# A change to a kernel

A Trainium2 kernel in raw Bass. Each change is traced through the code before it is run; then its result is given, and at the end why.

## The inputs

From the reference program:

~~~python
kernel_name = 'mk_metaformer_d1_conv_nhwc256_r4_46091d'
~~~

The reference program's inputs, by name, type and shape:

~~~text
x: float32 [16, 56, 56, 64]
L0_conv_W_qkv: float32 [64, 192]
L0_conv_W_proj: float32 [64, 64]
L0_conv_b_proj: float32 [64]
L0_conv_W_k: float32 [64, 64]
L0_conv_W_gt: float32 [64, 64]
L0_ffn_gate_w: float32 [64, 8]
L0_ffn_gate_b: float32 [8]
L0_ffn_w1: float32 [8, 64, 256]
L0_ffn_b1: float32 [8, 256]
L0_ffn_w2: float32 [8, 256, 64]
L0_ffn_b2: float32 [8, 64]
~~~

## The kernel

This version passes the check below. Parts that the changes do not touch are left out, as marked.

~~~python
from contextlib import ExitStack
import concourse.bass as bass
from concourse import mybir
F32 = mybir.dt.float32
BF16 = mybir.dt.bfloat16
I32 = mybir.dt.int32
U32 = mybir.dt.uint32
ALU = mybir.AluOpType
ACT = mybir.ActivationFunctionType
AX = mybir.AxisListType.X
B, N, C = 16, 3136, 64
TP = 112
# ... lines 13 to 16 left out
ND = KEEP // 2
NS = ND // TP
NU = ND - R_MERGE
MN = NU + ND
H, HD = 8, C // 8
TOPK = MN // 8
SCALE = float(HD) ** -0.5
QP, QT = 122, 9
MP = QP * QT
SC = MP // 3
E, F = 8, 256
CAP = -(-5 * B * N // (4 * E))
XP, XG = 98, 4
# ... lines 30 to 32 left out
WIN = 8
# ... lines 34 to 37 left out
FMAX = 3.4028234e38
assert NT * TP == N and NS * TP == ND and MP == MN + 1 and NG * XP * XG == CAP
class Chain:
    def __init__(self, eng, sem):
        self.eng, self.sem, self.n = eng, sem, 0
    def then(self, ins):
        self.n += 1
        ins.then_inc(self.sem, 1)
        self.eng.wait_ge(self.sem, self.n)
    def after(self, ins, behind):
        self.n += 1
        ins.then_inc(self.sem, 1)
        if self.n > behind:
            self.eng.wait_ge(self.sem, self.n - behind)
    def all(self):
        if self.n:
            self.eng.wait_ge(self.sem, self.n)
    def clear(self):
        self.eng.sem_clear(self.sem)
        self.n = 0
def apart(eng, k):
    eng.sem_inc(k.passed, 1)
def tensors(nc, ctx):
    def sb(name, shape, dt=F32):
        return ctx.enter_context(nc.sbuf_tensor(name, shape, dt))
# ... lines 63 to 69 left out
def constants(nc, k, d):
    with ExitStack() as ctx:
        sb, ps, sem = tensors(nc, ctx)
# ... lines 73 to 76 left out
        raw = sb("wk_raw", [C, C])
# ... lines 78 to 106 left out
        def _(pe):
            pe.wait_ge(loaded, 16 * 9)
            pe.wait_ge(made, 4)
            pe.transpose(ptr[:, :], raw[:, :], k.ident[0:C, 0:C]).then_inc(turned, 1)
        @block.gpsimd
        def _(pool):
            pool.wait_ge(k.started, 1)
            pool.memset(k.pad[:, :], 1.0).then_inc(made, 1)
# ... lines 115 to 135 left out
            pool.iota(k.slot[:, :, :], pattern=[[0, QT], [1, 2 * WIN]], base=1, channel_multiplier=0, **kw).then_inc(made, 1)
# ... lines 137 to 140 left out
            pool.affine_select(out=k.pad[:, QT - 1:QT], in_=k.pad[:, QT - 1:QT], compare_op=ALU.not_equal,
                               fill=0.0, base=-(QP - 1), pattern=[[0, 1]], channel_multiplier=1).then_inc(made, 1)
            pool.wait_ge(made, 17)
BEHIND = [0, 1, 8, 10, 11, 12, 13, 14, 15, 16]
MARKS = 4
def rank(nc, k, d):
    with ExitStack() as ctx:
        sb, ps, sem = tensors(nc, ctx)
# ... lines 149 to 151 left out
        s1, mean, vs, ve, sd, r0, nt_, rs, sc = (small[:, i, :] for i in range(9))
# ... lines 153 to 164 left out
        ahead = sb("r_ahead", [1, NT])
# ... lines 166 to 191 left out
        def _(sp):
# ... lines 193 to 195 left out
            def body(i, u, first, more):
# ... lines 197 to 201 left out
                sp.dma_start(d.pr[bass.ds(b * NT, NT), :], prT[:, :]).then_inc(prob_stored, 16)
                sp.wait_ge(prob_stored, 16 * b + 16)
                row = d.pr[bass.ds(b * NT, NT), :].rearrange("(a j) p -> a (j p)", a=1)
                sp.dma_start(bcs[u][:, :], row.partition_broadcast(TP)).then_inc(prob_in, 16)
# ... lines 206 to 214 left out
        def _(pe):
            def sums(b, u):
                pe.wait_ge(normed, b + 1)
                for j in range(NT):
                    mm = pe.matmul(pc[0:C, 0:1], xls[u][:, j, :], k.ones[0:TP, 0:1], start=j == 0, stop=j == NT - 1)
                mm.then_inc(summed, 1)
# ... lines 221 to 230 left out
            def spread_max(b, u):
                pe.wait_ge(max_one, b + 1)
                pe.matmul(pc[0:TP, 2:3], k.ones[0:1, 0:TP], col[0:1, 3:4], start=True, stop=True).then_inc(max_all, 1)
            def add_up(b, u):
                pe.wait_ge(sum_one, b + 1)
                pe.matmul(pc[0:TP, 3:4], k.ones[0:TP, 0:TP], col[0:TP, 4:5], start=True, stop=True).then_inc(sum_all, 1)
# ... lines 237 to 240 left out
            def body(i, u, first, more):
# ... lines 242 to 245 left out
                for j in range(NT):
                    if j < NT - 1:
                        pe.wait_ge(compared, (NT - 1) * b + j + 1)
                        apart(pe, k)
                        for m in range(j + 1, NT):
                            mm = pe.matmul(pk[:, m:m + 1], greater[j % MARKS][:, m * TP:(m + 1) * TP], minus[:, :],
                                           start=False, stop=m == NT - 1 and j == NT - 2)
                        mm.then_inc(added, 1)
# ... lines 254 to 274 left out
        def _(dve):
# ... lines 276 to 279 left out
            def centre(b, u):
# ... lines 281 to 283 left out
                dve.tensor_tensor(xc[:, :, :], xt[:, :, :], mean.unsqueeze(2).to_broadcast([TP, NT, C]),
                                  ALU.subtract).then_inc(centred, 1)
# ... lines 286 to 298 left out
            def repeat_gate(b, u):
                dve.wait_ge(gated, b + 1)
                dve.tensor_scalar(gtb[:, :], k.ones[0:C, 0:TP], pc[0:C, 1:2], SCALE, ALU.mult, ALU.mult).then_inc(gtb_made, 1)
            def score(b, u):
                dve.wait_ge(weighted, b + 1)
                dve.wait_ge(normed, b + 1)
                link.then(dve.tensor_tensor(sq[:, :, :], xls[u][:, :, :], pw[:, :].unsqueeze(1).to_broadcast([TP, NT, C]), ALU.mult))
                link.then(dve.tensor_reduce(sc, sq[:, :, :], AX, ALU.add))
                dve.tensor_reduce(col[0:TP, 2:3], sc, AX, ALU.max).then_inc(maxed, 1)
            def largest(b, u):
                dve.wait_ge(max_turned, b + 1)
                dve.tensor_reduce(col[0:1, 3:4], pc[0:1, 16:16 + TP], AX, ALU.max).then_inc(max_one, 1)
            def exponentials(b, u):
# ... lines 312 to 325 left out
                dve.tensor_reduce(col[0:TP, 4:5], e, AX, ALU.add).then_inc(sum_one, 1)
# ... lines 327 to 334 left out
            def body(i, u, first, more):
# ... lines 336 to 338 left out
                for j in range(NT):
                    at, to = j * TP, (j + 1) * TP
# ... lines 341 to 359 left out
                dve.sem_inc(taken, 1)
# ... lines 361 to 369 left out
def count_ahead(dve, link, k, values, own, cnt, junk, tiles):
    n = tiles * TP
    for j in range(tiles):
        at, to = j * TP, (j + 1) * TP
# ... lines 374 to 378 left out
        link.after(dve.scalar_tensor_tensor(out=junk[2][:, 0:TP], in0=values[:, at:to], scalar=own[:, j:j + 1],
                                            in1=k.lower[:, :], op0=ALU.is_equal, op1=ALU.mult,
                                            accum_out=cnt[:, 2, j:j + 1]), 1)
# ... lines 382 to 388 left out
def merge(nc, k, d):
    with ExitStack() as ctx:
        sb, ps, sem = tensors(nc, ctx)
# ... lines 392 to 398 left out
        top = sb("m_top", [TP, NS, WIN])
# ... lines 400 to 436 left out
        def _(sp):
# ... lines 438 to 440 left out
            sp.sem_inc(left, 1)
            def body(b, more):
                sp.wait_ge(mx_out, b + 1)
                sp.dma_start(d.mx[bass.ds(b * NS, NS), :], mxT[:, :]).then_inc(mx_stored, 16)
                sp.wait_ge(mx_stored, 16 * b + 16)
                row = d.mx[bass.ds(b * NS, NS), :].rearrange("(a j) p -> a (j p)", a=1)
                sp.dma_start(bc[:, :], row.partition_broadcast(TP)).then_inc(mx_in, 16)
# ... lines 448 to 460 left out
                sp.sem_inc(left, 1)
# ... lines 462 to 465 left out
        def _(pe):
            pe.wait_ge(ready, 1)
            def guess(b):
                for t in range(QT):
                    mm = pe.matmul(pa[0][0:C, 0, 0:C], qkt[:, 1, t, :], qkt[:, 1, t, :], start=t == 0, stop=t == QT - 1)
                for t in range(QT):
                    mm = pe.matmul(pa[0][0:C, 1, 0:1], qkt[:, 1, t, :], k.ones[0:QP, 0:1], start=t == 0, stop=t == QT - 1)
                mm.then_inc(gram, 1)
                pe.wait_ge(bdiag, b + 1)
                for t in range(QT):
                    mm = pe.matmul(pa[1][0:QP, t // 5, (t % 5) * (C + H):(t % 5 + 1) * (C + H)],
                                   qkT[:, 0, t * QP:(t + 1) * QP], gbd[:, :], start=True, stop=True)
                mm.then_inc(guessed, 1)
            def body(b, first):
                pe.wait_ge(rows_in, 16 * b + 16)
                for i in range(NS):
                    g, j = split(i)
                    mm = pe.transpose(pa[0][:, g, j * TP:(j + 1) * TP], sd[:, i, :], k.ident[0:TP, 0:TP])
                mm.then_inc(rows_turned, 1)
                pe.wait_ge(rows_T, 2 * b + 2)
                apart(pe, k)
                for i in range(NS):
                    for h in range(2):
                        mm = pe.matmul(pa[1 + 2 * h][0:TP, 0, i * C:(i + 1) * C],
                                       sdT[h * C:(h + 1) * C, i * TP:(i + 1) * TP], k.wk[h * C:(h + 1) * C, :],
                                       start=True, stop=True)
                        mm.then_inc(k_made, 1)
                pe.wait_ge(metric, b + 1)
                apart(pe, k)
                for h in range(2):
                    for i in range(NS):
                        g, j = split(i)
                        mm = pe.transpose(pa[2 * h][0:C, g, j * TP:(j + 1) * TP], kq[:, i, h * C:(h + 1) * C],
                                          k.ident[0:TP, 0:TP])
                    mm.then_inc(a_turned, 1)
                pe.wait_ge(a_out, 2 * b + 2)
                pe.wait_ge(b_out, 2 * b + 2)
                for i in range(NS):
                    if i >= 2:
                        pe.wait_ge(sim_out, NS * b + i - 1)
                    for g in range(2):
                        mm = pe.matmul(pa[i % 2 * 2][0:TP, g, 0:ND // 2], aT[:, i * TP:(i + 1) * TP],
                                       bT[:, g * (ND // 2):(g + 1) * (ND // 2)], start=True, stop=True)
                    mm.then_inc(simmed, 1)
# ... lines 510 to 515 left out
                for t in range(NS):
                    for i in range(NS):
                        mm = pe.matmul(pa[0][0:TP, 0, t * (C + 1):(t + 1) * (C + 1)], om[:, i, t * TP:(t + 1) * TP],
                                       src1[:, i, :], start=i == 0, stop=i == NS - 1)
                mm.then_inc(segmented, 1)
                for i in range(NS):
                    mm = pe.matmul(pa[3][0:C, 0, 0:NU], sd[:, i, 0:C], um[:, i, :], start=i == 0, stop=i == NS - 1)
                mm.then_inc(unmerged, 1)
                pe.wait_ge(merged, b + 1)
                apart(pe, k)
                for i in range(NS):
                    g, j = split(i)
                    mm = pe.transpose(pa[2][0:C, g, j * TP:(j + 1) * TP], seg[:, i, 0:C], k.ident[0:TP, 0:TP])
                mm.then_inc(m_turned, 1)
# ... lines 530 to 548 left out
        def _(act):
# ... lines 550 to 552 left out
            def body(b, first):
# ... lines 554 to 581 left out
                act.activation(xmT[:, ND:MN], pa[3][0:C, 0, 0:NU], ACT.Copy).then_inc(xm_out, 1)
# ... lines 583 to 601 left out
        def _(pool):
            with pool.Fori(0, B) as b:
# ... lines 604 to 610 left out
                pool.tensor_tensor(rest[:, :, :], qkT[:, :, :], qkp[0][:, :, :], ALU.subtract).then_inc(cut, 1)
# ... lines 612 to 615 left out
                pool.tensor_tensor(rest[:, :, :], rest[:, :, :], qkp[1][:, :, :], ALU.subtract).then_inc(cut, 1)
# ... lines 617 to 623 left out
        def _(dve):
# ... lines 625 to 632 left out
            def estimate(b):
                dve.wait_ge(guessed, b + 1)
                for g, (t0, t1) in enumerate(((0, 5), (5, QT))):
                    r = pa[1][0:QP, g, 0:(t1 - t0) * (C + H)].rearrange("p (t c) -> p t c", c=C + H)
                    dve.tensor_tensor(prod[:, t0:t1, :], r[:, :, 0:C], qkt[:, 0, t0:t1, :], ALU.mult)
                    last = dve.tensor_scalar(st[:, 3, t0:t1, :], r[:, :, C:C + H], 1.0 / MN, None, ALU.mult)
# ... lines 639 to 648 left out
                dve.tensor_copy(k.stat[:, bass.ds(b * H, H), 0, :], st[:, 0, :, :].rearrange("p t h -> p h t"))
                dve.tensor_scalar(k.stat[:, bass.ds(b * H, H), 1, :], st[:, 2, :, :].rearrange("p t h -> p h t"),
                                  -0.5 * SLOPE, None, ALU.mult).then_inc(free, 1)
            def body(b, first):
                dve.wait_ge(k_sq, b + 1)
                dve.tensor_reduce(nrm[:, 0, :], kq[:, :, :].rearrange("p i (h c) -> p (i h) c", h=2), AX,
# ... lines 655 to 660 left out
                for i in range(NS):
                    dve.wait_ge(sim_out, NS * b + i + 1)
                    apart(dve, k)
                    link.then(dve.max(top[:, i, :], sim[i % 2][:, :]))
                    dve.max_index(ati[:, i, :], top[:, i, :], sim[i % 2][:, :]).then_inc(sim_used, 1)
                mx, at, rho, mg, rp, g0, g1, c1, rc = (small[:, i, :] for i in range(9))
                dve.tensor_copy(mx, top[:, :, 0]).then_inc(maxed, 1)
                dve.wait_ge(sim_used, NS * b + NS)
                link.then(dve.tensor_copy(at, ati[:, :, 0]))
# ... lines 670 to 677 left out
                link.then(dve.tensor_scalar(mg, rho, float(R_MERGE), None, ALU.is_lt))
                link.then(dve.tensor_scalar(rp, rho, float(R_MERGE), None, ALU.subtract))
                for i in range(NS):
                    dve.tensor_scalar(om[:, i, :], k.iota[0:TP, :], at[:, i:i + 1], mg[:, i:i + 1], ALU.is_equal, ALU.mult)
                    last = dve.tensor_scalar(um[:, i, :], k.iota[0:TP, 0:NU], rp[:, i:i + 1], None, ALU.is_equal)
                last.then_inc(onehot, 1)
                link.then(dve.tensor_scalar(g0, rho, float(ND - R_MERGE), None, ALU.add))
                link.then(dve.tensor_tensor(g1, at, g0, ALU.subtract))
                link.then(dve.tensor_tensor(g1, g1, mg, ALU.mult))
                link.then(dve.scalar_tensor_tensor(out=g1, in0=g0, scalar=k.goff[0:TP, :], in1=g1, op0=ALU.add, op1=ALU.add))
                dve.tensor_copy(k.gidx[:, bass.ds(b * NS, NS)], g1)
                link.then(dve.tensor_scalar(k.goff[:, :], k.goff[:, :], float(MP), None, ALU.add))
# ... lines 690 to 698 left out
                apart(dve, k)
                link.clear()
# ... lines 701 to 704 left out
            link.clear()
HEADS = B * H
HP = PARTS * HD
SUMK = PARTS * HP
AUG = SUMK + 2
CHUNKS = 3
CT = QT // CHUNKS
CW = CT * QP
VC = 32
NV = HD + 1
# ... lines 715 to 721 stand in the diff
FIRST_TILES = 5
COUNTS = 3
STEP = (0.9, 0.5)
# ... lines 725 to 731 stand in the diff
        sb, ps, sem = tensors(nc, ctx)
        qs, ks = ([sb(f"a_{x}{p}", [SUMK, MP], BF16) for p in range(2)] for x in ("q", "k"))
        qt, kt = ([sb(f"a_{x}{p}", [AUG, MP], BF16) for p in range(2)] for x in ("qt", "kt"))
        vh = [sb(f"a_v{p}", [QP, QT, VC]) for p in range(2)]
        sc = [sb(f"a_s{p}", [QP, QT, MN]) for p in range(2)]
# ... lines 737 to 743 stand in the diff
        weigh = sb("a_weigh", [QP, QP], BF16)
        aim = sb("a_aim", [QP, QT])
        te = [sb(f"a_te{p}", [QP, QT]) for p in range(2)]
        moved = sb("a_moved", [QP, QT])
        sums = [sb(f"a_sums{r}", [QP, QT]) for r in range(COUNTS - 1)]
        last_sums = [sb(f"a_last_sums{p}", [QP, QT]) for p in range(2)]
        peaks = sb("a_peaks", [QP, 2, QT])
        peak = sb("a_peak", [QP, QT])
        cut = sb("a_cut", [QT, 2, QP], BF16)
        near = sb("a_near", [QP, QT, QUARTERS, WIN])
        rest = sb("a_rest", [QP, QT, QUARTERS * WIN])
# ... lines 755 to 772 stand in the diff
        s_in, t_in = ([sem(f"a_{x}{p}") for p in range(2)] for x in ("s_in", "t_in"))
        block = ctx.enter_context(nc.Block())
        def wait(eng, s, value):
            if not isinstance(value, int) or value > 0:
                eng.wait_ge(s, value)
        def steps(eng, step):
            def alone(s):
# ... lines 780 to 789 stand in the diff
        @block.sync
        def _(sp):
            def operands(h, q_, k_, signal):
                for i in range(PARTS):
                    sp.dma_start(k_[i * HP:(i + 1) * HP, :], d.kT[bass.ds(h * HP, HP), :]).then_inc(signal, 16)
                    part = d.qT[bass.ds(h * HP + i * HD, HD), :].unsqueeze(0).to_broadcast([PARTS, HD, MP])
                    sp.dma_start(q_[i * HP:(i + 1) * HP, :], part).then_inc(signal, 16)
            def step(s, p, old, last, late, now, ahead):
                if not isinstance(s, int) or s + 2 < HEADS:
                    wait(sp, scored, 2 * QT * (s + 1))
                    operands(s + 2, qs[p], ks[p], s_in[p])
                if now:
                    wait(sp, peak_cut, s + 1)
                    dst = d.peak[bass.ds(2 * s, 2), :].rearrange("m (t q) -> t m q", q=QP)
# ... lines 804 to 810 stand in the diff
                if old and p == 0:
                    wait(sp, normed, s - 2)
                    pair = s // 2 - 2
                    cols = H // 2
                    dst = d.o[bass.ds((pair // cols) * MP, MP), bass.ds((pair % cols) * 2 * HD, 2 * HD)]
                    sp.dma_start(dst.rearrange("(t p) c -> p t c", p=QP), osb[:, :, :]).then_inc(o_stored, 16)
            sp.wait_ge(k.started, 2)
            operands(0, qs[0], ks[0], s_in[0])
            steps(sp, step)
# ... lines 820 to 826 stand in the diff
                wait(pe, evacuated, 2 * n - 1)
# ... lines 828 to 833 stand in the diff
                if t == 0 and late:
                    wait(pe, flagged, 2 * s)
                apart(pe, k)
                pe.matmul(psS[0:QP, HALF:2 * HALF], q_, ks[o][:, HALF:2 * HALF], start=True, stop=True)
                pe.matmul(psS[0:QP, 2 * HALF:MN], q_, ks[o][:, 2 * HALF:MN], start=True, stop=True).then_inc(scored, 1)
            def fill(h, q, j):
                n = SLOTS * h + j
# ... lines 841 to 848 stand in the diff
                    out = psT[(q + j) % 2]
# ... lines 850 to 870 stand in the diff
                wait(pe, flagged, 2 * done(s - 1))
                wait(pe, normed, s - 3)
                apart(pe, k)
                for t in range(QT):
                    mm = pe.matmul(psS[0:QP, R_AT + t * NV:R_AT + (t + 1) * NV], oT[t // CT][:, t % CT * QP:(t % CT + 1) * QP],
                                   fold[:, :], start=True, stop=True)
                mm.then_inc(folded, 1)
            def step(s, p, old, last, late, now, ahead):
                o = 1 - p
                if last:
                    for i in range(2):
                        fill(s - 2, p, i)
                if old:
                    turn_back(s)
                for i in range(SLOTS - LATE_SLOTS):
                    if now and i == 2:
                        wait(pe, peaked, s + 1)
                        wait(pe, normed, s - 2)
# ... lines 889 to 907 stand in the diff
        def _(act):
# ... lines 909 to 935 stand in the diff
                            wait(act, aimed, 5 * s + (2 if t == 0 else 3))
# ... lines 937 to 949 stand in the diff
                        if t >= 2:
                            wait(act, counted[0], QT * (s + 1) + t - 1)
                        count(0, junk[0][t % 2], sc[o], t, aim, sums[0])
            steps(act, step)
        @block.vector
        def _(dve):
            link = Chain(dve, k.chain)
            def move(s, p, r, half):
                n = FIRST_TILES if half == 0 else QT
                at = slice(0, n) if half == 0 else slice(FIRST_TILES, QT)
                slope = k.stat[:, bass.ds(s, 1), 1, at].rearrange("p a t -> p (a t)")
                wait(dve, counted[r], QT * s + n)
                link.then(dve.scalar_tensor_tensor(out=moved[:, at], in0=sums[r][:, at], scalar=float(2 * AIM - MN),
                                                   in1=slope, op0=ALU.add, op1=ALU.mult))
# ... lines 964 to 975 stand in the diff
                        mx.then_inc(windowed, 1)
                    else:
                        link.after(mx, 9)
            def order():
                link.all()
                for t in range(QT):
                    link.after(dve.max(cand[:, t, 0:WIN], near[:, t, :, :].rearrange("p g w -> p (g w)")), QT - 1)
                for t in range(QT):
                    link.after(dve.match_replace(rest[:, t, :], cand[:, t, 0:WIN],
                                                 near[:, t, :, :].rearrange("p g w -> p (g w)"), LOWEST), QT - 1)
# ... lines 986 to 994 stand in the diff
                link.then(dve.tensor_tensor(dist, half, tie, ALU.add))
                link.then(dve.tensor_tensor(pick[:, :, :], k.slot[:, :, :], dist.unsqueeze(2).to_broadcast([QP, QT, 2 * WIN]),
# ... lines 997 to 1027 stand in the diff
                                      accum_out=peaks[:, i, t:t + 1]).then_inc(evacuated, 1)
            def normalise(s, p):
                q = 1 - p
                wait(dve, folded, s - 2)
                r = psS[0:QP, R_AT:R_AT + QT * NV].rearrange("p (t c) -> p t c", c=NV)
                link.then(dve.reciprocal(rows[:, :], r[:, :, HD]))
                if q == 0:
                    wait(dve, o_stored, 8 * (s - 3))
                dve.tensor_tensor(osb[:, :, q * HD:(q + 1) * HD], r[:, :, 0:HD],
                                  rows[:, :].unsqueeze(2).to_broadcast([QP, QT, HD]), ALU.mult).then_inc(normed, 1)
            def split_peak(s):
                wait(dve, peak_turned, s + 1)
                wait(dve, peak_stored, 16 * s)
                turned = psS[0:QT, PEAK_AT:PEAK_AT + QP]
                link.then(dve.tensor_scalar(cut[:, 0, :], turned, -1.0, None, ALU.mult))
                dve.scalar_tensor_tensor(out=cut[:, 1, :], in0=turned, scalar=-1.0, in1=cut[:, 0, :], op0=ALU.mult,
                                         op1=ALU.subtract).then_inc(peak_cut, 1)
            def step(s, p, old, last, late, now, ahead):
                o = 1 - p
                l = s - 1
# ... lines 1048 to 1069 stand in the diff
                    search(l, o)
                if ahead:
# ... lines 1072 to 1098 stand in the diff
                apart(dve, k)
            for p in range(2):
# ... lines 1101 to 1108 stand in the diff
            dve.tensor_tensor(fold[:, :], fold[:, :], k.ident[0:CHUNKS * VC, 2 * VC:2 * VC + NV], ALU.add).then_inc(k.started, 1)
            steps(dve, step)
            link.all()
            link.clear()
JB = 4
PB = 8
def project(nc, k, d):
    with ExitStack() as ctx:
        sb, ps, sem = tensors(nc, ctx)
# ... lines 1118 to 1131 left out
        (idx_made, y_turned, y_out, projected, added, squared, varied, rooted, normed, t_turned, t_out,
         logits, shifted, exped, hot, counted, placed, row_made) = (sem("p_" + x) for x in (
             "idx_made", "y_turned", "y_out", "projected", "added", "squared", "varied", "rooted", "normed",
             "t_turned", "t_out", "logits", "shifted", "exped", "hot", "counted", "placed", "row_made"))
# ... lines 1136 to 1139 left out
        def batches(eng, body):
            for u in range(2):
                body(0, u, True, B > 2)
            if B > 4:
                with eng.Fori(1, B // 2 - 1) as i:
# ... lines 1145 to 1150 left out
        def _(sp):
            def load(i, u):
                b = 2 * i + u
                kept = d.xs[bass.ds(b * N, KEEP), :].rearrange("(r two) c -> r two c", two=2)
                sp.dma_start(kept[:, 1, :], d.o[bass.ds(b * MP, ND), :]).then_inc(dst_put[u], 16)
                sp.dma_start(xts[u][:, :, :], d.x[bass.ds(b * N, N), :].rearrange("(j p) c -> p j c", p=TP)).then_inc(x_in[u], 16)
                sp.wait_ge(src_in[u], 16 * NS * (i + 1))
                sp.dma_start(kept[:, 0, :].rearrange("(i p) c -> p i c", p=TP), srcs[u][:, :, :]).then_inc(src_put[u], 16)
            def body(i, u, first, more):
                b = 2 * i + u
                sp.wait_ge(normed, b + 1)
                apart(sp, k)
                sp.dma_start(d.x2[bass.ds(b * N, N), :].rearrange("(j p) c -> p j c", p=TP), x2s[u][:, :, :]).then_inc(stored[u], 16)
# ... lines 1164 to 1208 left out
        def _(pe):
            def turn(src_, turned, out, b):
                for q in range(NJ):
# ... lines 1212 to 1214 left out
                    for j in range(JB):
                        mm = pe.transpose(psT[q % 2][0:C, j * TP:(j + 1) * TP], src_[:, q * JB + j, :], k.ident[0:TP, 0:TP])
                    mm.then_inc(turned, 1)
            pe.wait_ge(row_made, 1)
            def body(i, u, first, more):
# ... lines 1220 to 1223 left out
                for j in range(NT):
                    mm = pe.matmul(psP[:, j // PB, (j % PB) * C:(j % PB + 1) * C], yT[:, j * TP:(j + 1) * TP],
                                   k.wproj[:, :], start=True, stop=True)
                mm.then_inc(projected, 1)
# ... lines 1228 to 1230 left out
                for j in range(NT):
                    mm = pe.matmul(psL[:, j * E:(j + 1) * E], tT[:, j * TP:(j + 1) * TP], k.wgate[:, :], start=True, stop=True)
                mm.then_inc(logits, 1)
# ... lines 1234 to 1236 left out
                pe.matmul(psC[:, 256:256 + NT * E], k.ones[0:TP, 0:TP], ohf, start=True, stop=True).then_inc(counted, 1)
# ... lines 1238 to 1241 left out
        def _(act):
            def body(i, u, first, more):
# ... lines 1244 to 1255 left out
                act.activation(pe_[:, :, :], lg[:, :, :], ACT.Exp).then_inc(exped, 1)
            batches(act, body)
        @block.vector
        def _(dve):
            link = Chain(dve, k.chain)
            dve.memset(yT[C:C + 1, :], 1.0).then_inc(k.chain, 1)
            dve.memset(tT[C:C + 1, :], 1.0).then_inc(row_made, 1)
            dve.wait_ge(k.chain, 1)
# ... lines 1264 to 1268 left out
            def indices(i, u):
                b = 2 * i + u
                dve.tensor_copy(gis[u][:, :], k.gidx[:, bass.ds(b * NS, NS)])
                dve.tensor_copy(ris[u][:, :], k.ranks[:, bass.ds(b * NT, NT)]).then_inc(idx_made, 1)
            for u in range(2):
                indices(0, u)
            def body(i, u, first, more):
# ... lines 1276 to 1291 left out
                dve.tensor_tensor(t[:, :, :], x2[:, :, :], per_token(mean, C), ALU.subtract).then_inc(added, 1)
# ... lines 1293 to 1301 left out
                dve.tensor_tensor(lg[:, :, :], pl, per_token(lm, E), ALU.subtract).then_inc(shifted, 1)
                dve.wait_ge(exped, b + 1)
# ... lines 1304 to 1340 left out
def experts(nc, k, d):
    with ExitStack() as ctx:
        sb, ps, sem = tensors(nc, ctx)
# ... lines 1344 to 1365 left out
        def pairs(eng, body, expert=None):
# ... lines 1367 to 1393 left out
        def _(pool):
# ... lines 1395 to 1399 left out
            with pool.Fori(0, E) as e:
                pool.tensor_copy(w1e[:, :], w1[:, bass.ds(e, 1), :].rearrange("p a f -> p (a f)")).then_inc(copied, 1)
                pool.wait_ge(copied, 3 * e + 1)
                apart(pool, k)
                pool.tensor_copy(w2e[:, :, :], w2[:, bass.ds(e, 1), :, :].rearrange("p a c n -> p (a c) n")).then_inc(copied, 1)
                pool.wait_ge(copied, 3 * e + 2)
                apart(pool, k)
                pool.tensor_copy(b2e[:, :], b2[:, bass.ds(e, 1), :].rearrange("p a n -> p (a n)")).then_inc(copied, 1)
# ... lines 1408 to 1410 left out
        def _(pe):
# ... lines 1412 to 1414 left out
            def body(n):
                for u in range(2):
                    pe.wait_ge(x_in[u], 16 * n + 16)
                    apart(pe, k)
                    for s in range(XG):
                        mm = pe.transpose(psX[u][:, s * XP:(s + 1) * XP], xg[u][:, s, :], k.ident[0:XP, 0:XP])
                    mm.then_inc(turned, 1)
# ... lines 1422 to 1427 left out
                for u in range(2):
# ... lines 1429 to 1431 left out
                    for s in range(XG):
                        at = slice(s * C, (s + 1) * C)
                        for c in range(2):
                            mm = pe.matmul(psY[u][:, at], hT[u][c][:, s * XP:(s + 1) * XP], w2e[:, c, :], start=c == 0, stop=c == 1)
                    mm.then_inc(outed, 1)
# ... lines 1437 to 1463 left out
def combine(nc, k, d):
    with ExitStack() as ctx:
        sb, ps, sem = tensors(nc, ctx)
# ... lines 1467 to 1508 left out
        def _(dve):
            link = Chain(dve, k.chain)
            def index(b, u):
                dve.tensor_copy(wi[u][:, :], k.widx[:, bass.ds(b * NT, NT)]).then_inc(wi_made, 1)
# ... lines 1513 to 1540 left out
def launch_program(nc, d, upto=9, debug=None):
    with ExitStack() as ctx:
        sb, ps, sem = tensors(nc, ctx)
        k = type("Kept", (), {})()
        k.started, k.passed, k.chain = sem("started"), sem("passed"), sem("chain")
        k.ident = sb("ident", [128, 128])
        k.ones = sb("ones", [128, 128])
# ... lines 1548 to 1553 left out
        k.slot = sb("slot", [QP, QT, 2 * WIN])
        k.keepst = sb("keepst", [TP, E, NT])
        k.pad = sb("pad", [QP, QT])
# ... lines 1557 to 1573 left out
        d.pr = nc.dram_tensor("pr", [B * NT, TP], F32).ap()
        d.mx = nc.dram_tensor("mx", [B * NS, TP], F32).ap()
# ... lines 1576 to 1609 left out
~~~

## The check

Each version is built for the chip and then run in the instruction-level simulator with its race detector on. The run must end, and the outputs must be finite and agree with the reference within bounds. A version can fail by a data race, a semaphore race, a deadlock, NaN or inf, wrong values, a read of memory that it has not written, or a refusal by the build. The simulator fills memory that was never written with NaN and refuses most reads of bytes that still belong to an earlier tile.

## Change 1, to the kernel above

~~~diff
--- before.py
+++ after.py
@@ -715,7 +715,10 @@
 PAIRS = [(0, 1), (2, 3), (4, 5), (6, 7), (8,)]
 PER = len(PAIRS)
 SLOTS = CHUNKS * PER
-RING = 3
+RING = 4
+TRIPLES = QT // CHUNKS
+SPENT = [1, 2, 2, 3, 3]
+READY = {1: 0, 2: 1, 4: 2}
 EDGES = [0, 275, 549, 823, MN]
 QUARTERS = len(EDGES) - 1
 HALF = 512
@@ -725,7 +728,9 @@
 DROP = -32768.0
 LOWEST = -1.0e30
 R_AT, PEAK_AT, FLAG_AT = 1104, 1280, 1408
-LATE_SLOTS = 2
+LATE_SLOTS = 3
+AHEAD = 3
+EXP_SPAN = 18
 assert CHUNKS * CT == QT and FLAG_AT + QT <= 1536
 def attend(nc, k, d):
     with ExitStack() as ctx:
@@ -737,7 +742,7 @@
         signs = [sb(f"a_signs{t}", [QP, MN], BF16) for t in range(QT)]
         junk = [[sb(f"a_junk{r}{i}", [QP, MN], BF16) for i in range(2)] for r in range(COUNTS - 1)]
         below = [sb(f"a_below{i}", [QP, MN]) for i in range(3)]
-        drops = [sb(f"a_drops{t}", [QP, MP], BF16) for t in range(QT)]
+        drops = sb("a_drops", [QP, QT, MP], BF16)
         pT = [sb(f"a_pT{i}", [QP, 2, CW]) for i in range(RING)]
         oT = [sb(f"a_oT{c}", [CHUNKS * VC, CW]) for c in range(CHUNKS)]
         fold = sb("a_fold", [CHUNKS * VC, NV])
@@ -755,18 +760,19 @@
         cand = sb("a_cand", [QP, QT, 2 * WIN])
         pick = sb("a_pick", [QP, QT, 2 * WIN])
         kth = sb("a_kth", [QP, QT])
-        tmp = sb("a_tmp", [QP, 6, QT])
-        bad = sb("a_bad", [QP, QT])
+        raw = sb("a_raw", [QP, QT])
+        reach = sb("a_reach", [QP, QT])
+        tmp = sb("a_tmp", [QP, 7, QT])
+        bad = sb("a_bad", [QP, QT + 1])
         flag = sb("a_flag", [1, 1 + QT], I32)
-        anybad = sb("a_anybad", [1, 1])
         rows = sb("a_rows", [QP, QT])
         osb = sb("a_o", [QP, QT, 2 * HD])
         psS = ps("a_psS", [128, 1536])
         psT = [ps(f"a_psT{i}", [QP, 2, 512]) for i in range(2)]
         psO = ps("a_psO", [128, 512])
-        (scored, evacuated, aimed, windowed, flagged, flag_sum, masked, filled, exped, valued, o_out,
+        (scored, evacuated, aimed, windowed, flagged, flag_sum, settled, masked, filled, exped, valued, o_out,
          folded, normed, peaked, peak_turned, peak_cut, peak_stored, o_stored) = (sem("a_" + x) for x in (
-             "scored", "evacuated", "aimed", "windowed", "flagged", "flag_sum", "masked", "filled",
+             "scored", "evacuated", "aimed", "windowed", "flagged", "flag_sum", "settled", "masked", "filled",
              "exped", "valued", "o_out", "folded", "normed", "peaked", "peak_turned", "peak_cut", "peak_stored",
              "o_stored"))
         counted = [sem(f"a_counted{r}") for r in range(COUNTS)]
@@ -780,10 +786,10 @@
                 step(s, s % 2, *(0 <= s - back < HEADS for back in (3, 2, 1, 0, -1)))
             for s in range(-1, 4):
                 alone(s)
-            with eng.Fori(2, HEADS // 2 - 1) as i:
-                for p in range(2):
-                    step(2 * i + p, p, True, True, True, True, True)
-            for s in range(HEADS - 2, HEADS + 3):
+            with eng.Fori(1, HEADS // 4 - 1) as i:
+                for p in range(4):
+                    step(4 * i + p, p % 2, True, True, True, True, True)
+            for s in range(HEADS - 4, HEADS + 3):
                 alone(s)
         def done(heads):
             return min(heads, HEADS) if isinstance(heads, int) else heads
@@ -804,7 +810,7 @@
                     sp.dma_start(dst, cut[:, :, :]).then_inc(peak_stored, 16)
                     wait(sp, filled, SLOTS * (s - 1))
                     operands(s, qt[p], kt[p], t_in[p])
-                    wait(sp, valued, SLOTS * (s - 1))
+                    wait(sp, valued, CHUNKS * TRIPLES * (s - 1))
                     sp.dma_start(vh[p][:, :, 0:HD], d.v[bass.ds(s, 1), :, :].rearrange("h p (t c) -> (h p) t c", c=HD)).then_inc(t_in[p], 16)
                     wait(sp, peak_stored, 16 * (s + 1))
                     sp.dma_start(qt[p][SUMK:AUG, :], d.peak[bass.ds(2 * s, 2), :]).then_inc(t_in[p], 16)
@@ -820,7 +826,7 @@
             sp.wait_ge(o_stored, 16 * (HEADS // 2))
         @block.tensor
         def _(pe):
-            def score(s, o, t, now, late):
+            def score(s, p, o, t, now, late, last):
                 n = QT * (s + 1) + t
                 if t == 0:
                     pe.wait_ge(s_in[o], 16 * PARTS * (s + 3 - o))
@@ -828,6 +834,9 @@
                 apart(pe, k)
                 q_ = qs[o][:, t * QP:(t + 1) * QP]
                 pe.matmul(psS[0:QP, 0:HALF], q_, ks[o][:, 0:HALF], start=True, stop=True).then_inc(scored, 1)
+                if t == 0 and last:
+                    for i in range(SLOTS - LATE_SLOTS + 1, SLOTS):
+                        slot(s - 2, p, i)
                 wait(pe, evacuated, 2 * n)
                 if t == 0 and now:
                     wait(pe, peak_cut, s + 1)
@@ -841,8 +850,9 @@
                 c, m = divmod(j, PER)
                 if j == 0:
                     pe.wait_ge(t_in[q], 8 * (2 * PARTS + 2) * (h - q + 2))
-                if j == 0:
-                    wait(pe, masked, h + 1)
+                    pe.wait_ge(settled, h + 1)
+                if j % PER == 0:
+                    wait(pe, masked, QT * h + CT * (c + 1))
                 wait(pe, exped, n - 1)
                 apart(pe, k)
                 for x, u in enumerate(PAIRS[m]):
@@ -850,21 +860,26 @@
                     pe.matmul(out[:, x, 0:CW], kt[q][:, u * QP:(u + 1) * QP], qt[q][:, c * CW:(c + 1) * CW],
                               start=True, stop=False)
                     for t in range(CT):
-                        mm = pe.matmul(out[:, x, t * QP:(t + 1) * QP], drops[c * CT + t][:, u * QP:(u + 1) * QP],
+                        mm = pe.matmul(out[:, x, t * QP:(t + 1) * QP], drops[:, c * CT + t, u * QP:(u + 1) * QP],
                                        weigh[:, :], start=False, stop=t == CT - 1)
                 mm.then_inc(filled, 1)
-            def values(h, q, j):
-                n = SLOTS * h + j
+            def values(h, q, c, g):
+                last = max(u // 2 for u in range(CHUNKS * g, CHUNKS * (g + 1)))
+                if g == 0:
+                    wait(pe, o_out, CHUNKS * h + c)
+                wait(pe, exped, SLOTS * h + PER * c + last + 1)
+                apart(pe, k)
+                for u in range(CHUNKS * g, CHUNKS * (g + 1)):
+                    at = (u % CHUNKS) * VC
+                    mm = pe.matmul(psO[at:at + VC, 0:CW], vh[q][:, u, :], pT[(PER * c + u // 2) % RING][:, u % 2, :],
+                                   start=g == 0, stop=g == TRIPLES - 1)
+                mm.then_inc(valued, 1)
+            def slot(h, q, j):
                 c, m = divmod(j, PER)
-                if m == 0:
-                    wait(pe, o_out, CHUNKS * h + c)
-                wait(pe, exped, n + 1)
-                apart(pe, k)
-                for x, u in enumerate(PAIRS[m]):
-                    g = u % CHUNKS
-                    mm = pe.matmul(psO[g * VC:(g + 1) * VC, 0:CW], vh[q][:, u, :], pT[j % RING][:, x, :],
-                                   start=u < CHUNKS, stop=u >= QT - CHUNKS)
-                mm.then_inc(valued, 1)
+                if j + 2 < SLOTS:
+                    fill(h, q, j + 2)
+                if m in READY:
+                    values(h, q, c, READY[m])
             def turn_back(s):
                 wait(pe, o_out, CHUNKS * (s - 2))
                 wait(pe, evacuated, 2 * QT * done(s + 1))
@@ -889,19 +904,20 @@
                         apart(pe, k)
                         pe.transpose(psS[0:QT, PEAK_AT:PEAK_AT + QP], peak[:, :], k.ident[0:QP, 0:QP]).then_inc(peak_turned, 1)
                     if last:
-                        values(s - 2, p, i)
-                        if i + 2 < SLOTS:
-                            fill(s - 2, p, i + 2)
+                        slot(s - 2, p, i)
                 if late:
                     wait(pe, flagged, 2 * s - 1)
                     apart(pe, k)
-                    pe.matmul(psS[0:1, FLAG_AT:FLAG_AT + QT], k.ones[0:QP, 0:1], bad[:, :], start=True,
+                    pe.matmul(psS[0:1, FLAG_AT:FLAG_AT + QT + 1], k.ones[0:QP, 0:1], bad[:, :], start=True,
                               stop=True).then_inc(flag_sum, 1)
+                if last:
+                    slot(s - 2, p, SLOTS - LATE_SLOTS)
                 for t in range(QT):
                     if ahead:
-                        score(s, o, t, now, late)
-                    if last and t < LATE_SLOTS:
-                        values(s - 2, p, SLOTS - LATE_SLOTS + t)
+                        score(s, p, o, t, now, late, last)
+                    elif last and t == 0:
+                        for i in range(SLOTS - LATE_SLOTS + 1, SLOTS):
+                            slot(s - 2, p, i)
             pe.wait_ge(k.started, 2)
             steps(pe, step)
         @block.scalar
@@ -909,27 +925,28 @@
             def exponentials(h, q, j):
                 n = SLOTS * h + j
                 w = len(PAIRS[j % PER])
-                wait(act, valued, n - RING + 1)
+                back = j - RING if j >= RING else max(x for x in range(SLOTS) if x % RING == j % RING) - SLOTS
+                wait(act, valued, CHUNKS * TRIPLES * h + TRIPLES * (back // PER) + SPENT[back % PER])
                 wait(act, filled, n + 1)
                 act.activation(pT[j % RING][:, 0:w, :], psT[(q + j) % 2][:, 0:w, 0:CW], ACT.Exp).then_inc(exped, 1)
             def take_out(h, c):
                 wait(act, folded, h)
-                wait(act, valued, SLOTS * h + PER * (c + 1))
+                wait(act, valued, TRIPLES * (CHUNKS * h + c + 1))
                 act.activation(oT[c][:, :], psO[0:CHUNKS * VC, 0:CW], ACT.Copy).then_inc(o_out, 1)
             def count(r, out, s_, t, at, total):
                 act.activation(out[:, :], s_[:, t, :], ACT.Sign, bias=at[:, t:t + 1], scale=-1.0,
                                accum_out=total[:, t:t + 1]).then_inc(counted[r], 1)
             def step(s, p, old, last, late, now, ahead):
                 o = 1 - p
-                if old:
-                    take_out(s - 3, CHUNKS - 1)
                 i = 0
-                for n in range(2 * QT):
-                    while last and i < SLOTS and i * 2 * QT <= n * SLOTS:
+                for n in range(3 * QT):
+                    while last and i < SLOTS and i * EXP_SPAN <= n * SLOTS:
                         if i > PER and i % PER == 1:
                             take_out(s - 2, i // PER - 1)
                         exponentials(s - 2, p, i)
                         i += 1
+                    if last and n == 2 * QT + 2:
+                        take_out(s - 2, CHUNKS - 1)
                     t = n % QT
                     if n < QT and now:
                         if t in (0, FIRST_TILES):
@@ -937,13 +954,12 @@
                         if t >= 2:
                             wait(act, counted[1], QT * s + t - 1)
                         count(1, junk[1][t % 2], sc[p], t, te[p], sums[1])
-                    elif now:
+                    elif QT <= n < 2 * QT and now:
                         if t in (0, FIRST_TILES):
                             wait(act, aimed, 5 * s + (4 if t == 0 else 5))
                         wait(act, windowed, QT * (s - 1) + t + 1)
                         count(2, signs[t], sc[p], t, te[p], last_sums[p])
-                for t in range(QT):
-                    if ahead:
+                    elif n >= 2 * QT and ahead:
                         if t == 0:
                             wait(act, aimed, 5 * s + 6)
                         wait(act, evacuated, 2 * (QT * (s + 1) + t + 1))
@@ -964,12 +980,14 @@
                 dve.scalar_tensor_tensor(out=te[p][:, at], in0=moved[:, at], scalar=STEP[r], in1=(te[p] if r else aim)[:, at],
                                          op0=ALU.mult, op1=ALU.add).then_inc(aimed, 1)
             def window(l, o, t):
+                if t == 0:
+                    wait(dve, aimed, 5 * l + 5)
                 wait(dve, counted[2], QT * l + t + 1)
                 dve.scalar_tensor_tensor(out=below[t % 3][:, :], in0=sc[o][:, t, :], scalar=te[o][:, t:t + 1],
                                          in1=signs[t][:, :], op0=ALU.subtract, op1=ALU.min).then_inc(k.chain, 1)
                 link.n += 1
-            def nearest(t):
-                dve.wait_ge(k.chain, link.n - (t < QT - 1))
+            def nearest(t, behind):
+                dve.wait_ge(k.chain, link.n - behind)
                 for g in range(QUARTERS):
                     mx = dve.max(near[:, t, g, :], below[t % 3][:, EDGES[g]:EDGES[g + 1]])
                     if g == 0:
@@ -986,9 +1004,11 @@
                 for t in range(QT):
                     link.after(dve.max(cand[:, t, WIN:2 * WIN], rest[:, t, :]), QT - 1)
             def search(l, o):
-                half, tie, dist, ends, odd, odder = (tmp[:, i, :] for i in range(6))
+                half, tie, dist, ends, odd, odder, far = (tmp[:, i, :] for i in range(7))
                 link.after(dve.tensor_scalar(half, last_sums[o][:, :], 0.5, TOPK - MN / 2, ALU.mult, ALU.add), 9)
                 link.after(dve.tensor_reduce(ends, near[:, :, :, WIN - 1], AX, ALU.max), 9)
+                link.then(dve.scalar_tensor_tensor(out=reach[:, :], in0=te[o][:, :], scalar=-1.0, in1=te[o][:, :], op0=ALU.mult, op1=ALU.max))
+                link.after(dve.tensor_scalar(reach[:, :], reach[:, :], 1.98, None, ALU.min), 9)
                 link.all()
                 link.after(dve.tensor_scalar(tie, cand[:, :, 0], 0.0, 0.5, ALU.is_ge, ALU.mult), 9)
                 link.then(dve.tensor_scalar(odd, cand[:, :, 1], 0.0, None, ALU.is_ge))
@@ -997,31 +1017,38 @@
                                             ALU.is_equal))
                 link.then(dve.tensor_tensor(pick[:, :, :], pick[:, :, :], cand[:, :, :], ALU.mult))
                 link.then(dve.tensor_reduce(kth[:, :], pick[:, :, :], AX, ALU.add))
+                link.after(dve.tensor_tensor(raw[:, :], te[o][:, :], kth[:, :], ALU.add), 9)
                 link.after(dve.scalar_tensor_tensor(out=odder, in0=kth[:, :], scalar=0.0, in1=odd, op0=ALU.is_ge, op1=ALU.add), 9)
+                link.after(dve.scalar_tensor_tensor(out=far, in0=kth[:, :], scalar=-2.0, in1=reach[:, :], op0=ALU.mult, op1=ALU.is_ge), 9)
                 link.then(dve.tensor_tensor(ends, ends, kth[:, :], ALU.is_gt))
-                link.then(dve.scalar_tensor_tensor(out=odd, in0=kth[:, :], scalar=-0.99, in1=odder, op0=ALU.is_le, op1=ALU.add))
+                link.then(dve.tensor_tensor(odd, far, odder, ALU.add))
                 link.then(dve.tensor_tensor(odder, odd, ends, ALU.add))
-                dve.tensor_tensor(bad[:, :], odder, k.pad[:, :], ALU.mult).then_inc(flagged, 1)
-            def mask_tile(l, o, t):
+                link.then(dve.tensor_tensor(bad[:, 0:QT], odder, k.pad[:, :], ALU.mult))
+                dve.tensor_reduce(bad[:, QT:QT + 1], bad[:, 0:QT], AX, ALU.add).then_inc(flagged, 1)
+            def mask(l, o, t):
                 if t % CT == 0:
                     wait(dve, filled, SLOTS * (l - 1) + PER * (t // CT + 1))
-                return dve.tensor_scalar(drops[t][:, 0:MN], sc[o][:, t, :], te[o][:, t:t + 1], kth[:, t:t + 1],
-                                         ALU.subtract, ALU.is_lt)
-            def slow(l, o, t):
-                link.then(dve.tensor_copy(below[0][:, :], sc[o][:, t, :]))
+                dve.tensor_scalar(drops[:, t, 0:MN], sc[o][:, t, :], raw[:, t:t + 1], None, ALU.is_lt).then_inc(masked, 1)
+            def repair(l, o, t):
+                turn = below[0][:, :], below[1][:, :]
+                row = sc[o][:, bass.ds(t, 1), :].rearrange("p a n -> p (a n)")
+                out = drops[:, bass.ds(t, 1), 0:MN].rearrange("p a n -> p (a n)")
+                top = cand[:, 0, 0:WIN]
+                link.then(dve.tensor_copy(turn[1], row))
+                link.then(dve.max(top, turn[1]))
+                link.then(dve.match_replace(turn[0], top, turn[1], -FMAX))
                 link.clear()
-                with dve.Fori(0, (TOPK - 1) // WIN):
-                    link.then(dve.max(cand[:, t, 0:WIN], below[0][:, :]))
-                    link.then(dve.match_replace(below[1][:, :], cand[:, t, 0:WIN], below[0][:, :], -FMAX))
-                    link.then(dve.tensor_copy(below[0][:, :], below[1][:, :]))
+                with dve.Fori(0, ((TOPK - 1) // WIN - 1) // 2):
+                    for i in range(2):
+                        link.then(dve.max(top, turn[i]))
+                        link.then(dve.match_replace(turn[1 - i], top, turn[i], -FMAX))
                     link.clear()
-                link.then(dve.max(cand[:, t, 0:WIN], below[0][:, :]))
-                link.then(dve.memset(te[o][:, t:t + 1], 0.0))
-                link.then(dve.tensor_copy(kth[:, t:t + 1], cand[:, t, (TOPK - 1) % WIN:(TOPK - 1) % WIN + 1]))
-                link.then(dve.tensor_scalar(drops[t][:, 0:MN], sc[o][:, t, :], te[o][:, t:t + 1], kth[:, t:t + 1],
-                                            ALU.subtract, ALU.is_lt))
+                link.then(dve.max(top, turn[0]))
+                link.then(dve.tensor_copy(raw[:, bass.ds(t, 1)], top[:, (TOPK - 1) % WIN:(TOPK - 1) % WIN + 1]))
+                link.then(dve.tensor_scalar(out, row, top[:, (TOPK - 1) % WIN:(TOPK - 1) % WIN + 1], None, ALU.is_lt))
                 link.clear()
             def evacuate(s, o, t):
+                wait(dve, masked, QT * (s - 1) + t + 1)
                 for i, (a, b) in enumerate(((0, HALF), (HALF, MN))):
                     wait(dve, scored, 2 * (QT * (s + 1) + t) + i + 1)
                     dve.tensor_scalar(sc[o][:, t, a:b], psS[0:QP, a:b], 1.0, None, ALU.mult, ALU.max,
@@ -1048,22 +1075,21 @@
                 link.all()
                 link.clear()
                 if late:
-                    wait(dve, aimed, 5 * s)
                     window(l, o, 0)
                 for t in range(QT):
                     if late:
                         if t < QT - 1:
                             window(l, o, t + 1)
-                        nearest(t)
+                        nearest(t, t < QT - 1)
                     if now and t == 0:
                         move(s, p, 0, 1)
                     if old and t == 2:
                         normalise(s, p)
+                    if now and t == 3:
+                        split_peak(s)
                     if now and t == 4:
-                        split_peak(s)
-                    if now and t == 3:
                         move(s, p, 1, 0)
-                    if now and t == 6:
+                    if now and t == 7:
                         move(s, p, 1, 1)
                 if late:
                     order()
@@ -1072,27 +1098,29 @@
                     stat = k.stat[:, bass.ds(s + 1, 1), 0, :].rearrange("p a t -> p (a t)")
                     dve.tensor_copy(aim[:, :], stat).then_inc(aimed, 1)
                 if late:
-                    for t in range(QT):
-                        link.after(mask_tile(l, o, t), 9)
-                    wait(dve, flag_sum, s)
-                    sums_ = psS[0:1, FLAG_AT:FLAG_AT + QT]
-                    link.then(dve.tensor_copy(flag[:, 1:QT + 1], sums_))
-                    dve.tensor_reduce(anybad[:, :], sums_, AX, ALU.add).then_inc(flagged, 1)
+                    for t in range(AHEAD):
+                        mask(l, o, t)
+                        if t == AHEAD - 2:
+                            wait(dve, flag_sum, s)
+                            dve.tensor_copy(flag[:, :], psS[0:1, FLAG_AT:FLAG_AT + QT + 1]).then_inc(flagged, 1)
                     wait(dve, flagged, 2 * s)
-                    link.then(dve.tensor_copy(flag[:, 0:1], anybad[:, :]))
-                    with dve.If(dve.value_load(flag[0:1, 0:1]) > 0):
-                        link.clear()
-                        for t in range(QT):
-                            with dve.If(dve.value_load(flag[0:1, t + 1:t + 2]) > 0):
-                                slow(l, o, t)
-                            link.clear()
+                    apart(dve, k)
+                    link.all()
                     link.clear()
-                    dve.sem_inc(masked, 1)
+                    with dve.If(dve.value_load(flag[0:1, QT:QT + 1]) > 0):
+                        wait(dve, filled, SLOTS * l)
+                        apart(dve, k)
+                        with dve.Fori(0, QT) as t:
+                            with dve.If(dve.value_load(flag[0:1, bass.ds(t, 1)]) > 0):
+                                repair(l, o, t)
+                    dve.sem_inc(settled, 1)
                 for t in range(QT):
                     if ahead:
                         if t == QT - 1:
                             move(s + 1, o, 0, 0)
                         evacuate(s, o, t)
+                    if late and t + AHEAD < QT:
+                        mask(l, o, t + AHEAD)
                 if ahead:
                     wait(dve, evacuated, 2 * QT * (s + 2))
                     dve.tensor_tensor(peak[:, :], peaks[:, 0, :], peaks[:, 1, :], ALU.max).then_inc(peaked, 1)
@@ -1101,8 +1129,7 @@
                 link.then(dve.memset(vh[p][:, :, :], 0.0))
                 link.then(dve.memset(vh[p][:, :, HD:NV], 1.0))
                 link.then(dve.memset(kt[p][64:AUG, :], 1.0))
-            for t in range(QT):
-                dve.memset(drops[t][:, MN:MP], 1.0)
+            dve.memset(drops[:, :, MN:MP], 1.0)
             link.then(dve.memset(bad[:, :], 0.0))
             link.then(dve.tensor_scalar(weigh[:, :], k.ident[0:QP, 0:QP], DROP, None, ALU.mult))
             link.then(dve.tensor_tensor(fold[:, :], k.ident[0:CHUNKS * VC, 0:NV], k.ident[0:CHUNKS * VC, VC:VC + NV], ALU.add))
~~~

### Trace

1. The diff in order.
 - Constants: RING 3 to 4, TRIPLES = 3, SPENT, READY, LATE_SLOTS 2 to 3, AHEAD = 3, EXP_SPAN = 18.
 - `drops` becomes one tensor [QP, QT, MP]; `raw` and `reach` are new, `tmp` has 7 rows, `bad` has QT+1 columns, `anybad` goes, and semaphore `settled` is new.
 - `steps`: the loop goes from 2 steps a trip to 4.
 - SP: the `valued` count becomes 9 per head.
 - PE: late slots move inside `score`; `fill` waits on `settled` and on `masked` per chunk; `values` goes by triples; the flag matmul is one column wider.
 - ACT: `valued` waits, the place of `take_out`, one merged 27-trip loop.
 - DVE: `window`, `nearest`, `search`, `mask`, `repair`, `evacuate`, the step order, one memset.

2. Steps. HEADS = 128. `alone` runs -1..3; the loop runs i = 1..30 with `Fori(1, 31)`, so s = 4..123; the tail is 124..130. Fori bounds elsewhere, `Fori(1, B // 2 - 1)` after two prologue batches, are end-exclusive in the same way. Parity p % 2 equals s % 2 since 4i is even. At s = 123 all five flags hold; at s = 4 too (s - 3 = 1). No head is skipped or doubled.

3. Space. `drops` holds the same 9 rows of 1098 bf16. pT gains 2*366*4 = 2928 bytes per partition; the small tensors add under 200. KEEP and the other live tensors are not all printed. MN = MP - 1 = 1097, so sc is 2*9*1097*4 = 78984; signs 19746; junk 4*2194 = 8776; below 13164; drops 19764; pT 11712; oT 4392; vh 2304; qs, ks, qt, kt 8*2196 = 17568. That is about 176.4 KB, plus near and rest at 2304, cand and pick at 1152. The persistent tensors are unseen, so no total forms; growth is about 3 KiB.

4. PE slots and READY. PAIRS per chunk: m = 0 (u0,1), m1 (2,3), m2 (4,5), m3 (6,7), m4 (8). Triple 0 needs u0..2, last pair 1; triple 1 u3..5, pair 2; triple 2 u6..8, pair 4. READY {1:0, 2:1, 4:2} agrees. `u // 2` and `u % 2` match the pair layout. SPENT: pair 0 after triple 0 (1), pair 1 (u3) after triple 1 (2), pair 2 at 2, pair 3 at 3, pair 4 at 3. It agrees.

5. Does the pT ring close? For j >= 4, back = j-4. For j = 0: max x with x % 4 == 0 below 15 is 12, back = -3, so back // 5 = -1 and back % 5 = 2, giving 9h - 3 + 2 = 9h-1: slot 12 of the previous head is chunk 2, m = 2, SPENT 2, total 9(h-1)+6+2 = 9h-1. It agrees. j = 3: x = 11, back = -4, m = 1, 2, 9h-1. j = 1: 13, 9h; j = 2: 14, 9h. Deadlock: `fill(j+2)` precedes `values` and waits for exped n-1, that is slot j. Exp of j=5 needs slot 1 spent, 2 triples, issued at slot 2, whose fill(4) waits exped slots 0..2. At slot 4, fill(6) waits exped 5 slots, j = 4 needing slot 0's triple 0, issued at slot 1. At slot 6, fill(8) needs exp slot 6, which needs slot 2's triple 1 from slot 2. Exp j = 7 needs slot 3, SPENT 3, issued at slot 4. All are earlier.

6. psT. fill j waits exped n-1, that is all through slot j-2, the same buffer. Across heads, q flips with 15 slots: (q+j)%2 at q+15 → head h+1 slot 0 uses 1-q, slot 14 of head h uses q, slot 13 uses 1-q. fill(h+1, 0) waits exped 15(h+1)-1, through slot 13. It holds.

7. psO and take_out. `values` with g = 0 waits o_out 3h + c, the earlier chunk evacuated. ACT's take_out for c = 0 precedes exponentials at i = 6, c = 1 at i = 11, c = 2 at n = 20. Are all 15 slots issued by n = 20? i*18 <= n*15: i = 14 needs n >= 16.8, so n = 17. Yes. take_out(c=0) waits valued 3(3h+1), which needs slot 4's triple 2, hence exp slots 0..4 and exp i = 5 was also issued. PE at slot 4 does fill(6) first, needing exped through slot 4 only. Good. Then slot 6 with triple 0 of chunk 1 waits for o_out. take_out waits `folded` h: head h-1's fold reads oT. Step s has head h = s-2; turn_back(s) folds head s-3, count s-2 = h. PE's `turn_back(s)` waits o_out 3(s-2), from step s-1's take_out. It no longer needs step s's ACT. ACT's wait is satisfied in step s.

8. turn_back position. It runs in step s after the first two fills and waits `evacuated` 2*9*done(s+1), `flagged` 2*done(s-1) and normed. Its psS columns R_AT 1104..1256 lie in bank 2 (1024..1535), as do the scores 1024..1096, PEAK_AT 1280 and FLAG_AT 1408..1417. FLAG_AT + 10 = 1418, inside 1536. The DVE reader of the last head's flags is waited: flagged 2(s-1) after the copy of step s-1.

9. Does the late slot in `score` deadlock? In step s at t = 0: PE issues matmul 1, then slots 13 and 14, (SLOTS-LATE_SLOTS+1 = 13), slot 12 before the loop. Slot 12 fill(14) waits masked QT*h + 3*3 only at j % 5 == 0, so not at 14; fill(10) is at slot 8. For head h = s-2, masking is done by DVE in step h+1 = s-1, complete. settled h+1 = s-1: DVE's step s-1 increments settled. Its initial value is zero and first late step s = 1 gives 1; fill(0) at step 2 waits 1. Good.
 Exp 13 and 14 must not need later scores. ACT issues i = 13 at n >= 15.6, 16, i = 14 at 17, both before `n >= 2*QT`, where the evacuated wait lies. Up to n = 17 ACT runs counts 1 and 2, which wait `aimed` 5s+2..5s+5 and `windowed` QT(s-1)+t+1, from DVE's first loop in step s. DVE does those before ahead. DVE's first loop uses `normalise` at t = 2 (waits folded s-2, PE turn_back early) and `split_peak` at t = 3 (peak_turned, PE at i = 2). PE at i = 2 waits peaked s+1 from the previous step. No cycle so far.
 The flag matmul: PE before it does slots 0..11 needing exp through 11, values slot 11 is triple 0 of chunk 2 (m = 1), exp through 11, and fill(13) through 11. Exp 11 issues at n = 14 (165*... 198 <= 210). Count 2 at n = 9..13 waits windowed tiles 1..5 of DVE. DVE gives those in the first loop. Fine.

10. DVE `mask` t = 0 waits filled 15(l-1) + 5, head l-1 = s-2, PE in this step slot 2. mask t = 1, 2 same chunk. flag_sum s then, PE after slots 0..11. `settled` later. Repair waits filled 15*l, l = s-1, that is all fills of head s-2: slot 12's fill(14). PE's slot 12 fill(14) needs exp slot 12, ACT n = 15. Independent of settled. Does the repair's wait also cover drops of tiles 3..8, later remasked? `mask(t+AHEAD)` for t >= 3 runs after repair in DVE, using raw, so a repaired tile t >= 3 is masked again with raw equal to the repaired threshold: same answer. For tile 0..2, drops repaired after the mask. `link.all`, apart and clear precede. Repair's write to drops against the earlier mask write: mask increments `masked`, not chain; is it waited? `wait(dve, flagged, 2*s)` comes from the tensor_copy before mask 2. The repair first write to drops follows many chained waits, yet mask(2)'s completion is not explicitly waited on. `mask` t = 0, 1 precede; writes to the same bytes t = 0..2 by the same engine. The Trainium skill states VectorE is strict FIFO with a pipeline drain, though its warning concerns read-after-write. What orders this write-after-write is that the chained waits of `repair` intervene, on instructions issued after `mask(2)`.

11. `fill` reading. PE waits masked 9h + 3(c+1) and settled h+1. Mask increments land in order; repaired tiles end before settled. For tiles 3..8 masked comes after. Count per head 9, so 9h+9 at the end. `evacuate(s, o, t)` waits masked 9(s-1)+t+1, since sc[o] tile t of head l = s-1 (o parity) is overwritten by head s+1. In step s the mask of tile t: loop t = 0: evacuate(0), then mask(3). evacuate(3) at t = 3 follows mask(3) at t = 0. evacuate needs mask t done: issued at t-3. Good. s = 0: 9*(-1)+t+1 <= 0 is skipped for t <= 8; s = -1 too. In the tail, `ahead` false at s = 127, 128, late runs at s = 128; mask loop runs without evacuate. Yes. mask t = 3 waits filled 15(l-1)+10, available from PE slots of step s, up to slot 7 (fill 9). t = 6 waits filled 15*l, fill(14) at slot 12, before score. It holds.

12. Is `raw` visible to mask? raw is written by `link.after(..., 9)`, then later `link.then` waits n exactly, covering raw. far waits through later `then` on ends. `odd` reads `far` and `odder` after the `then(ends)`. reach: first `then` then `after`, then `link.all`. te[o] reads: move's last writes increment aimed; window t = 0 waits aimed 5l+5, so closed. Count: aimed per head is 5: copy (1), move(0,0) 2, move(0,1) 3, move(1,0) 4, move(1,1) 5; ACT waits 5s+6 for the next copy. It agrees.

13. Race on `te`/`aim` WAR: `dve.tensor_copy(aim)` unchanged. count 0 in ACT at n >= 18 uses junk[0] and sums[0]; wait aimed 5s+6. sums[0] reader move unchanged. `move(1, half 1)` moved to t = 7 and waits counted[1] QT*s+9: ACT's count 1 is n = 0..8, waiting aimed 5s+3 from move(0,1) at t = 0. ACT exponentials interleaved at n <= 8: i up to 7 (7*18 = 126 <= 135). These need PE fills, needing nothing of DVE's later work except turn_back (normed s-3) and peak transpose's normed s-2, from DVE t = 2. PE at i = 2 waits normed s-2 while DVE at t = 2 normalise waits folded s-2 done before in turn_back. DVE reaches t = 2 only after window(3): counted[2] QT*l+4 of the previous step. Good. take_out's `folded` also earlier.

14. The k.chain in `nearest`: window adds to chain by then_inc and n += 1; nearest(t) maxes for g = 0 `mx.then_inc(windowed)`, others `link.after(mx, 9)`, which add 3 to chain between. `dve.wait_ge(k.chain, link.n - behind)`: with window(t+1) just issued, behind 1. Same values as before. below[t % 3] WAR with window(t+3) after nearest(t): the chain waits one behind cover it.

15. normalise order versus FLAG psS bank: DVE reading bank 2 while PE writes in it. The flag matmul waits flagged 2s-1, PE. DVE between: copy waits flag_sum, then PE score bank 2 at t=0 late waits `flagged, 2*s` . The first score matmul writes bank 0 only and earlier waits evacuated (line 828-833 region). The DVE split_peak reads psS bank 2 at PEAK_AT after peak_turned s+1; is it finished before PE's flag matmul? Flag waits flagged 2s-1, from search issued after split_peak; semaphore on a later DVE instruction, FIFO with drains. normalise likewise. Good. For a step with `late` but not now (s = 128) nothing pending.
 When is peak transpose against normalise: PE at i = 2 waits normed s-2. Yes.

16. In `score`, `if t == 0 and now: wait peak_cut` after slots; fine. For s = -1, n = 0. For tail s = 127, `elif last and t == 0` runs 13, 14. At s = 129 (last, not late) fill etc. holds; ACT with `last` at n = 20 take_out. s = 130: old only: turn_back(130) waits o_out 3*128, available from s = 129. ACT does nothing.

17. SP: wait `valued` 9(s-1): vh[p] was used by head s-2, valued total 9(s-1). It is reached in step s, PE slot 14 at t = 0. `t_in[p]` for head s is consumed at step s+2. No cycle: SP's next operands only gate next step's score: s_in of head s+2 issued at top of SP step s, after scored 2*9*(s+1). For step s+1's scores. SP in step s is held until PE slot 14, fine. `wait(sp, filled, 15(s-1))` holds.

18. `flag` and value_load. flag copy writes [1, 10] to I32 [1, 1+QT] = 10 columns, from fp32 PSUM, converting; equals shape. bad QT+1 column is sum over QT; flag sum column positive iff any. bad initial memset covers it. value_load of flag[0, bass.ds(t,1)] with loop register t, inside a dve Fori: dynamic index. Visible after flagged 2s wait. `flagged` per head increments: bad reduce 1, copy 2. 2s-1 and 2s agree (head s-1 is the s-th). flag read by value_load vs next step's copy: same engine.
 `If` with nested Fori and If: link.clear inside repair, chain clear to 0 before the If. In repair, clear follows the `then` waits. Inside Fori an If not taken leaves chain 0. The clear at entry: `link.all(); link.clear()`, link.n 0 at Python level both ways. Semaphore clear ordering: the clearing engine itself is the only waiter and incrementer, and here the `then` waits or `link.all()` come before each clear. Good. Is `apart` needed? `passed` only marks separations.

19. repair arithmetic. TOPK = 1097//8 = 137, (136)//8 = 17 eliminations, then index 136 % 8 = 0. First outside: 1 elimination into turn[0]; Fori (17-1)//2 = 8 trips of 2 = 16; total 17, ending at turn[0]: i=0 turn0→turn1, i=1 turn1→turn0. Final max on turn[0]. `top` element 0 is the 137th. raw copy then drops is_lt scalar top; top fp32. Correct. It uses cand[:,0,0:WIN], no longer needed after search.

20. The main threshold changes from sc - te < kth to sc < raw = te + kth. Rounding: is the 137th element kept? kth is fl(sc - te) (with below = min(sc - te, sign)). Rounded raw may exceed sc by an ulp when the subtraction was inexact. The `far` test flags rows with -2*kth >= reach where reach = min(|te|, 1.98): i.e. kth <= -reach/2. With kth > -|te|/2, sc lies within about a factor two of te, so by Sterbenz the subtraction is exact, and te + kth = sc exactly. kth >= 0 is flagged by odder (is_ge). kth negative means below; sc = te + kth with te positive: sc in (te/2, te) exact. With te negative: sc = -( |te| + |kth|), below 1.5|te|: exact. te = 0: reach 0, -2kth >= 0 true for kth negative or zero, flagged. Cap 1.98 recalls -0.99. But does kth >= 0 count as one to be flagged? `odder` = (kth >= 0) + odd, where odd at that point is from lines not printed; they served the same flags. The old code summed odd=is_le flag + odder identically. It agrees.

21. Hazard: `link.then(bad[:,0:QT])` then reduce reads bad, waited. bad WAR versus the prior flag matmul: ordered by flag_sum s-1 wait in the previous step. The matmul of bad [122,10] fp32 to psS is in one bank, columns 1408..1417. Reduce of [QP, 9] into [QP,1] is legal.

22. Mask operands: tensor_scalar, fp32 in, bf16 out, one scalar pointer. The neighbouring `tensor_copy(flag)` from PSUM to int32 is legal. Concurrent PSUM bank use: DVE copies bank 2 at flag while PE after flag_sum does slot 12 into psT and psO, other banks, then score t=0 bank 0 only; bank 1 and 2 wait `flagged` 2s. Good.
 kt `evacuate`: PE's late slots touch no psS.

23. `drops` memset [:, :, MN:MP] is unlinked as before, before `started` from later link waits; `k.started` increments on the last fold instruction. Mask does not touch column MN. PE reads it much later, after masked. It closes through masked increments by later DVE instructions.

24. Weighing. The riskiest new access is PE's read of `drops` against repair and remask; `pe.wait_ge(settled, h + 1)` with the per-chunk masked wait closes it, and the repair waits `filled, SLOTS * l`. One weak place remains: `dve.sem_inc(settled, 1)` and mask(2) lacking a chain wait before repair, where the chained work of repair intervenes; mask(2) may also read raw before repair's late write. No count was found to disagree, so the forecast is a pass, with residual doubt on unseen lines.

Verdict before the run: it passes the check (chance of passing: 70 in 100).

### Result

The version passed the check. It also gave the right result on a Trainium2 chip.

## Why change 1 passed

A near version failed with a data race:

~~~text
RaceCondition: Single-core race (core 0)
WRITE(a_drops) without proper synchronization with prior op READ(a_drops) which is PE instruction #13973, but this WRITE is only synchronized with PE instructions through #13971.
Prior Instruction I-8238 :  PE Matmult out=[dt.float32@a_psT1_set:[[1024, 122], [1, 122]]] in=[dt.bfloat16@a_weigh_set:[[122, 122], [1, 122]], dt.bfloat16@a_drops_set+7564:[[9882, 122], [1, 122]]] start_tensor_calc=False stop_tensor_calc=False tile_size=(128, 128) tile_position=(0, 0) 
[cut]
~~~

From that version to this one:

~~~diff
--- before.py
+++ after.py
@@ -1045,5 +1045,6 @@
                     link.clear()
                 link.then(dve.max(top, turn[0]))
-                link.then(dve.tensor_scalar(out, row, cand[:, 0, (TOPK - 1) % WIN:(TOPK - 1) % WIN + 1], None, ALU.is_lt))
+                link.then(dve.tensor_copy(raw[:, bass.ds(t, 1)], top[:, (TOPK - 1) % WIN:(TOPK - 1) % WIN + 1]))
+                link.then(dve.tensor_scalar(out, row, top[:, (TOPK - 1) % WIN:(TOPK - 1) % WIN + 1], None, ALU.is_lt))
                 link.clear()
             def evacuate(s, o, t):
@@ -1108,4 +1109,6 @@
                     link.clear()
                     with dve.If(dve.value_load(flag[0:1, QT:QT + 1]) > 0):
+                        wait(dve, filled, SLOTS * l)
+                        apart(dve, k)
                         with dve.Fori(0, QT) as t:
                             with dve.If(dve.value_load(flag[0:1, bass.ds(t, 1)]) > 0):
~~~

The easiest place to break was `repair`, which may rewrite any of the nine tiles of `drops`, while the ordinary masks are staggered. Before the `If`, `mask` runs for three tiles only, and its `wait(dve, filled, SLOTS * (l - 1) + PER * (t // CT + 1))` covers chunk 0 of head l-1. The wait for `flag_sum` adds that PE has passed slot 11, which includes `fill` of slot 13. Slot 14 of that head may still be reading tiles 6, 7 and 8.

In this version `wait(dve, filled, SLOTS * l)` stands first inside the outer `If`. The count 15·l means that every fill of heads 0 to l-1 is complete, so `repair` cannot overtake a read.

The near version lacks that wait. Its message names a read at `a_drops_set+7564`: 7564 = 6·1098 + 8·122, so tile 6 and u = 8, the single pair of slot 14. That matmul is #13973, and the write is ordered only through #13971. The writer is cut from the message, but the code leaves only `repair`'s `tensor_scalar` into `out`: after the opening memset the one other write to tile 6 is `mask`, which waits 15·l there. The other line that differs, the `tensor_copy` into `raw`, lets the later `mask` of a repaired tile keep the repaired threshold; it adds no order against PE.

Forward, `pe.wait_ge(settled, h + 1)` and the `masked` wait per chunk hold the next head's fills back. The deciding rule comes from the message: a write needs synchronization with the earlier PE read.

The trace in hindsight. The forecast was right. Step 10 decided it: it found that "Repair waits filled 15*l" covers all fills of head s-2, and step 24 named that wait.

Step 8 is false in "R_AT 1104..1256": QT·NV is 9·9 = 81, so the columns are 1104 to 1184.

Step 13 is false in "i up to 7 (7*18 = 126 <= 135)": for n up to 8 the limit is 8·15 = 120, so i reaches 6; i = 7 comes at n = 9. Step 9 is false in part in "from DVE's first loop in step s": `aimed` 5s+2 comes from `move(s + 1, o, 0, 0)` in the second loop of step s-1. Step 20 is false in "from lines not printed": the diff prints the line that sets `odd`, from `cand[:, :, 1]` with `ALU.is_ge`. None of these slips alters a conclusion.

The doubt on `mask(2)` without a chain wait is closed by the chained waits of `repair` itself, which come before it writes `raw` and `drops`; the result settles space, whose total step 3 could not form.

To carry over. When masks are split into chunks with a wait per chunk, check that a rare repair path which may write any chunk waits for the readers of all chunks, not just those already masked.
